# A change to a kernel

A Trainium2 kernel in raw Bass. Each change is traced through the code before it is run; then its result is given, and at the end why.

## The inputs

From the reference program:

~~~python
kernel_name = 'mk_dlrm_tower_d1_rec_r8_52bc2c'
~~~

The reference program's inputs, by name, type and shape:

~~~text
dense_ctx: float32 [2048, 16]
ids: int32 [2048, 32]
tbl_0: float32 [1250, 64]
tbl_1: float32 [1000, 64]
tbl_2: float32 [125000, 64]
tbl_3: float32 [1000, 64]
tbl_4: float32 [125000, 64]
tbl_5: float32 [1250, 64]
tbl_6: float32 [12500, 64]
tbl_7: float32 [125000, 64]
tbl_8: float32 [1000, 64]
tbl_9: float32 [1250, 64]
tbl_10: float32 [1250, 64]
tbl_11: float32 [12500, 64]
tbl_12: float32 [12500, 64]
tbl_13: float32 [1000, 64]
tbl_14: float32 [1250, 64]
tbl_15: float32 [12500, 64]
tbl_16: float32 [12500, 64]
tbl_17: float32 [1000, 64]
tbl_18: float32 [1000, 64]
tbl_19: float32 [12500, 64]
tbl_20: float32 [12500, 64]
tbl_21: float32 [1000, 64]
tbl_22: float32 [12500, 64]
tbl_23: float32 [1000, 64]
tbl_24: float32 [1250, 64]
tbl_25: float32 [1000, 64]
tbl_26: float32 [1250, 64]
tbl_27: float32 [1250, 64]
tbl_28: float32 [1000, 64]
tbl_29: float32 [1250, 64]
tbl_30: float32 [1000, 64]
tbl_31: float32 [1000, 64]
W_top1: float32 [544, 512]
b_top1: float32 [512]
W_top2: float32 [512, 256]
b_top2: float32 [256]
W_top3: float32 [256, 1]
L0_rec_kernels: float32 [496, 64, 64]
~~~

## The kernel

This version passes the check below.

~~~python
from contextlib import ExitStack
import concourse.bass as bass
from concourse import mybir
ALU = mybir.AluOpType
ACT = mybir.ActivationFunctionType
F32 = mybir.dt.float32
F32R = mybir.dt.float32r
I32 = mybir.dt.int32
P = 128
FEATURES = 32
D = 64
BATCH = 2048
DENSE = 16
H1 = 512
H2 = 256
CHUNK = 512
CHUNKS = BATCH // CHUNK
TILES = CHUNK // P
ROWS = FEATURES // 2
UNITS = [(m, a) for m in range(ROWS) for a in range(m + 1)]
NU = len(UNITS)
NB = NU // 2
LEFT = FEATURES - 1
KGROUPS = sum(2 * m + 1 for m in range(ROWS))
KBLOCK = 4
KBLOCKS = KGROUPS // KBLOCK
KCOLS = KBLOCK * P
KSLOTS = 4
GSLOTS = 4
XSLOTS = 4
TSLOTS = 3
PSLOTS = 4
AHEAD = 2
ZGROUPS = 64
ZBANKS = -(-2 * NU // ZGROUPS)
Z_LAST_ROWS = 2 * (2 * NU % ZGROUPS) // 4
PAIR_PAD = 32
def unit_at(m, a):
    return m * (m + 1) // 2 + a
def k_groups(u):
    m, a = UNITS[u]
    return [m * m + 2 * a] if a == m else [m * m + 2 * a, m * m + 2 * a + 1]
K_LAST_UNIT = [next(u for u in range(NU) if KBLOCK * b + KBLOCK - 1 in k_groups(u)) for b in range(KBLOCKS)]
TURN_AT = {unit_at(m, 0): m + AHEAD for m in range(ROWS - AHEAD)}
K_SPLIT_AT = {}
for _b in range(KSLOTS, KBLOCKS):
    K_SPLIT_AT.setdefault(K_LAST_UNIT[_b - KSLOTS] + 1, []).append(_b)
def wait(eng, sem, c, per_chunk, n):
    if isinstance(c, int) and c * per_chunk + n <= 0:
        return
    eng.wait_ge(sem, c * per_chunk + n)
def program(nc, ids, dense, tables, kg, w1, w2, columns, y):
    ctx = ExitStack()
    with ctx:
        def sb(name, shape, dt=F32):
            return ctx.enter_context(nc.sbuf_tensor(name, shape, dt))
        def sem(name):
            return ctx.enter_context(nc.semaphore(name))
        x_hi = sb("x_hi", [P, LEFT, CHUNK], F32R)
        x_lo = sb("x_lo", [P, LEFT, CHUNK], F32R)
        x_pair = sb("x_pair", [P, XSLOTS, CHUNK])
        x_rows = sb("x_rows", [P, GSLOTS, TILES, 2 * D])
        k_ring = sb("k_ring", [P, KSLOTS, KCOLS], F32R)
        product = sb("product", [P, PSLOTS, 2, CHUNK])
        w1_sb = sb("w1_sb", [P, ZBANKS, H1])
        w2_sb = sb("w2_sb", [P, H1 // P, H2])
        columns_sb = sb("columns_sb", [P, H1 // P + 2 * (H2 // P)])
        b1_sb, b2_sb, w3_sb = columns_sb[:, 0:4], columns_sb[:, 4:6], columns_sb[:, 6:8]
        z_sb = sb("z_sb", [P, ZBANKS, CHUNK])
        h1_sb = sb("h1_sb", [P, H1 // P, CHUNK])
        h2_sb = sb("h2_sb", [P, H2 // P, CHUNK])
        ident = sb("ident", [P, P])
        selector = sb("selector", [P, 62])
        ids_sb = sb("ids_sb", [P, FEATURES * TILES], I32)
        dense_sb = sb("dense_sb", [P, TILES, PAIR_PAD])
        k_raw = h1_sb
        y_sb = h1_sb[0:1, 0, :]
        ps_t = ctx.enter_context(nc.psum_tensor("ps_t", [P, 2 * TSLOTS, CHUNK], F32))
        ps_z = ctx.enter_context(nc.psum_tensor("ps_z", [P, CHUNK], F32))
        ps_x = ctx.enter_context(nc.psum_tensor("ps_x", [P, CHUNK], F32))
        k_store = nc.dram_tensor("k_store", (P, KGROUPS * P), F32, kind="Internal").ap()
        weights_in = sem("weights_in")
        ones_set = sem("ones_set")
        consts_set = sem("consts_set")
        selector_set = sem("selector_set")
        ids_in = sem("ids_in")
        dense_in = sem("dense_in")
        gathered = [sem(f"gathered{s}") for s in range(GSLOTS)]
        may_gather = sem("may_gather")
        turned = sem("turned")
        hi_ready = sem("hi_ready")
        lo_ready = sem("lo_ready")
        x_ready = sem("x_ready")
        pair_ready = sem("pair_ready")
        k_raw_in = [sem(f"k_raw_in{s}") for s in range(KSLOTS)]
        k_hi_ready = sem("k_hi_ready")
        k_split = sem("k_split")
        k_stored = [sem(f"k_stored{s}") for s in range(KSLOTS)]
        k_loaded = [sem(f"k_loaded{s}") for s in range(KSLOTS)]
        t_ready = sem("t_ready")
        product_ready = sem("product_ready")
        sums_done = sem("sums_done")
        dense_free = sem("dense_free")
        z_copied = sem("z_copied")
        h1_summed = sem("h1_summed")
        h1_ready = sem("h1_ready")
        h2_summed = sem("h2_summed")
        h2_ready = sem("h2_ready")
        y_summed = sem("y_summed")
        y_ready = sem("y_ready")
        y_stored = sem("y_stored")
        WEIGHTS = 3 * 16
        block = ctx.enter_context(nc.Block())
        @block.sync
        def _(sp):
            for b in range(KBLOCKS + 2):
                if b < KBLOCKS:
                    if b >= KSLOTS:
                        sp.wait_ge(k_split, b - KSLOTS + 1)
                    for half in range(2):
                        sp.dma_start(k_raw[half * D:half * D + D, b % KSLOTS, :],
                                     kg[:, b * KCOLS:(b + 1) * KCOLS]).then_inc(k_raw_in[b % KSLOTS], 16)
                if b == 1:
                    sp.dma_start(w1_sb[:], w1.rearrange("(k p) n -> p k n", p=P)).then_inc(weights_in, 16)
                    sp.dma_start(w2_sb[:], w2.rearrange("(k p) n -> p k n", p=P)).then_inc(weights_in, 16)
                    sp.dma_start(columns_sb[:], columns).then_inc(weights_in, 16)
                if b >= 2:
                    o = b - 2
                    sp.wait_ge(k_split, o + 1)
                    sp.dma_start(k_store[:, o * KCOLS:(o + 1) * KCOLS],
                                 k_ring[:, o % KSLOTS, :].bitcast(F32)).then_inc(k_stored[o % KSLOTS], 16)
            for s in range(KSLOTS):
                sp.wait_ge(k_stored[s], 16 * (KBLOCKS // KSLOTS))
            with sp.Fori(1, CHUNKS) as c:
                for b in range(KBLOCKS):
                    if b < KSLOTS:
                        wait(sp, t_ready, c - 1, NU, K_LAST_UNIT[KBLOCKS + b - KSLOTS] + 1)
                    else:
                        wait(sp, t_ready, c, NU, K_LAST_UNIT[b - KSLOTS] + 1)
                    sp.dma_start(k_ring[:, b % KSLOTS, :].bitcast(F32),
                                 k_store[:, b * KCOLS:(b + 1) * KCOLS]).then_inc(k_loaded[b % KSLOTS], 16)
        @block.gpsimd
        def _(pool):
            nc.gpsimd.memset(ident[:], 1.0).then_inc(ones_set, 1)
            pool.wait_ge(ones_set, 1)
            nc.gpsimd.affine_select(out=ident[:], in_=ident[:], compare_op=ALU.is_equal, fill=0.0, base=0,
                                    pattern=[[-1, P]], channel_multiplier=1).then_inc(consts_set, 1)
            pool.wait_ge(consts_set, 1)
            with pool.Fori(0, CHUNKS) as c:
                pool.dma_start(ids_sb[:], ids[bass.ds(c * P, P), :]).then_inc(ids_in, 16)
                pool.wait_ge(ids_in, c * 16 + 16)
                pool.sem_inc(may_gather, 1)
                for m in range(ROWS):
                    if m >= GSLOTS:
                        pool.wait_ge(turned, c * ROWS + m - GSLOTS + 1)
                        pool.sem_inc(may_gather, 1)
                    for f in (2 * m, 2 * m + 1):
                        for t in range(TILES):
                            n = f * TILES + t
                            at = (f % 2) * D
                            nc.gpsimd.indirect_dma_start(
                                x_rows[:, m % GSLOTS, t, at:at + D], None, tables[f],
                                bass.IndirectOffsetOnAxis(ap=ids_sb[:, n:n + 1], axis=0),
                            ).then_inc(gathered[m % GSLOTS], 16)
                pool.wait_ge(dense_free, c + 1)
                pool.dma_start(dense_sb[:, :, Z_LAST_ROWS:Z_LAST_ROWS + DENSE],
                               dense[bass.ds(c * P, P), :].rearrange("p (t k) -> p t k", k=DENSE),
                               ).then_inc(dense_in, 16)
                pool.wait_ge(turned, c * ROWS + ROWS)
        def chunk_tensor(pe, c, first):
            def turn(m):
                uses = ROWS // GSLOTS
                wait(pe, gathered[m % GSLOTS], c, 32 * TILES * uses, 32 * TILES * (m // GSLOTS + 1))
                wait(pe, pair_ready, c, ROWS, m)
                for t in range(TILES):
                    ins = pe.transpose(ps_x[:, t * P:(t + 1) * P], x_rows[:, m % GSLOTS, t, :], ident[:])
                ins.then_inc(turned, 1)
            def stage1(u):
                m, a = UNITS[u]
                if u >= TSLOTS:
                    wait(pe, product_ready, c, NU, u - TSLOTS + 1)
                elif u == 0 and not first:
                    wait(pe, product_ready, c, NU, 0)
                    wait(pe, h1_ready, c, H1 // P, 0)
                    wait(pe, h2_ready, c, H2 // P, 0)
                if a == m:
                    wait(pe, x_ready, c, LEFT, 2 * m + 1)
                elif a == m - 1:
                    wait(pe, x_ready, c, LEFT, 2 * m)
                for g, k in enumerate(k_groups(u)):
                    b, at = divmod(k, KBLOCK)
                    if at == 0:
                        if first:
                            pe.wait_ge(k_split, b + 1)
                        else:
                            wait(pe, k_loaded[b % KSLOTS], c - 1, 16 * (KBLOCKS // KSLOTS),
                                 16 * (b // KSLOTS + 1))
                    weights = k_ring[:, b % KSLOTS, at * P:(at + 1) * P]
                    bank = ps_t[:, 2 * (u % TSLOTS) + g, :]
                    pe.matmul(bank, weights, x_hi[:, 2 * a + g, :], start=True, stop=False)
                    ins = pe.matmul(bank, weights, x_lo[:, 2 * a + g, :], start=False, stop=True)
                ins.then_inc(t_ready, 1)
            def stage2(n):
                wait(pe, product_ready, c, NU, 2 * n + 2)
                bank, at = divmod(4 * n, ZGROUPS)
                if at == 0:
                    wait(pe, z_copied, c, ZBANKS, bank)
                    if n == 0 and not first:
                        wait(pe, y_ready, c, 1, 0)
                pair = at // 4
                for k in range(4):
                    u, g = 2 * n + k // 2, k % 2
                    m, a = UNITS[u]
                    moving = x_pair[:, m % XSLOTS, :] if a == m and g == 1 else product[:, u % PSLOTS, g, :]
                    ins = pe.matmul(ps_z[32 * k:32 * k + 32, :], selector[:, 30 - 2 * pair:62 - 2 * pair],
                                    moving, start=(pair == 0),
                                    stop=(pair == ZGROUPS // 4 - 1 or (n == NB - 1 and k > 0)))
                ins.then_inc(sums_done, 1)
            def mlp():
                wait(pe, dense_in, c, 16, 16)
                for t in range(TILES):
                    ins = pe.matmul(ps_z[0:32, t * P:(t + 1) * P], dense_sb[:, t, :], ident[:],
                                    start=False, stop=(t == TILES - 1))
                ins.then_inc(dense_free, 1)
                if first:
                    pe.wait_ge(weights_in, WEIGHTS)
                wait(pe, product_ready, c, NU, NU)
                for n in range(H1 // P):
                    for k in range(ZBANKS):
                        if n == 0:
                            wait(pe, z_copied, c, ZBANKS, k + 1)
                        ins = pe.matmul(ps_t[:, n, :], w1_sb[:, k, n * P:(n + 1) * P], z_sb[:, k, :],
                                        start=(k == 0), stop=(k == ZBANKS - 1))
                    ins.then_inc(h1_summed, 1)
                for n in range(H2 // P):
                    for k in range(H1 // P):
                        wait(pe, h1_ready, c, H1 // P, k + 1)
                        ins = pe.matmul(ps_t[:, H1 // P + n, :], w2_sb[:, k, n * P:(n + 1) * P],
                                        h1_sb[:, k, :], start=(k == 0), stop=(k == H1 // P - 1))
                    ins.then_inc(h2_summed, 1)
                for k in range(H2 // P):
                    wait(pe, h2_ready, c, H2 // P, k + 1)
                    ins = pe.matmul(ps_z[0:1, :], w3_sb[:, k:k + 1], h2_sb[:, k, :],
                                    start=(k == 0), stop=(k == H2 // P - 1))
                ins.then_inc(y_summed, 1)
            for m in range(AHEAD):
                turn(m)
            for u in range(NU):
                if u in TURN_AT:
                    turn(TURN_AT[u])
                stage1(u)
                if u % 2 == 1 and u >= 3:
                    stage2((u - 3) // 2)
            stage2(NB - 1)
            mlp()
        @block.tensor
        def _(pe):
            pe.wait_ge(consts_set, 1)
            pe.wait_ge(selector_set, 3)
            chunk_tensor(pe, 0, True)
            with pe.Fori(1, CHUNKS) as c:
                chunk_tensor(pe, c, False)
        def chunk_vector(dve, c, first):
            def split_x(m):
                for f in range(2 * m, min(2 * m + 2, LEFT)):
                    lanes = slice((f % 2) * D, (f % 2) * D + D)
                    wait(dve, hi_ready, c, LEFT, f + 1)
                    dve.tensor_tensor(x_lo[lanes, f, :], x_pair[lanes, m % XSLOTS, :], x_hi[lanes, f, :],
                                      ALU.subtract).then_inc(lo_ready, 1)
            def split_k(b):
                dve.wait_ge(k_hi_ready, b + 1)
                dve.tensor_tensor(k_ring[D:P, b % KSLOTS, :], k_raw[D:P, b % KSLOTS, :],
                                  k_ring[D:P, b % KSLOTS, :], ALU.subtract).then_inc(k_split, 1)
            def multiply(u):
                m, a = UNITS[u]
                wait(dve, t_ready, c, NU, u + 1)
                if a == 0:
                    wait(dve, pair_ready, c, ROWS, m + 1)
                if u >= PSLOTS:
                    wait(dve, sums_done, c, NB, (u - PSLOTS) // 2 + 1)
                elif u == 0 and not first:
                    wait(dve, sums_done, c, NB, 0)
                slot = 2 * (u % TSLOTS)
                right = x_pair[:, m % XSLOTS, :]
                if a == m:
                    ins = dve.tensor_tensor(product[:, u % PSLOTS, 0, :], ps_t[:, slot, :], right, ALU.mult)
                else:
                    ins = dve.tensor_tensor(product[:, u % PSLOTS, :, :], ps_t[:, slot:slot + 2, :],
                                            x_pair[:, m % XSLOTS:m % XSLOTS + 1, :].to_broadcast([P, 2, CHUNK]),
                                            ALU.mult)
                ins.then_inc(product_ready, 1)
            if first:
                for b in range(KSLOTS):
                    split_k(b)
            for m in range(AHEAD):
                split_x(m)
            for u in range(NU):
                multiply(u)
                if first:
                    for b in K_SPLIT_AT.get(u, []):
                        split_k(b)
                if u in TURN_AT:
                    split_x(TURN_AT[u])
        @block.vector
        def _(dve):
            dve.memset(selector[:], 0.0).then_inc(selector_set, 1)
            dve.memset(dense_sb[:], 0.0).then_inc(dense_free, 1)
            dve.wait_ge(selector_set, 1)
            dve.memset(selector[0:D, 30:31], 1.0).then_inc(selector_set, 1)
            dve.memset(selector[D:P, 31:32], 1.0).then_inc(selector_set, 1)
            chunk_vector(dve, 0, True)
            with dve.Fori(1, CHUNKS) as c:
                chunk_vector(dve, c, False)
        def chunk_scalar(act, c, first):
            def copy_x(m):
                wait(act, turned, c, ROWS, m + 1)
                if m >= XSLOTS:
                    last = unit_at(m - XSLOTS, m - XSLOTS)
                    wait(act, product_ready, c, NU, last + 1)
                    wait(act, sums_done, c, NB, last // 2 + 1)
                elif m == 0 and not first:
                    wait(act, product_ready, c, NU, 0)
                    wait(act, sums_done, c, NB, 0)
                pair = x_pair[:, m % XSLOTS, :]
                act.copy(pair, ps_x[:]).then_inc(pair_ready, 1)
                wait(act, pair_ready, c, ROWS, m + 1)
                features = range(2 * m, min(2 * m + 2, LEFT))
                own = [slice((f % 2) * D, (f % 2) * D + D) for f in features]
                other = [slice((1 - f % 2) * D, (1 - f % 2) * D + D) for f in features]
                for f, lanes in zip(features, own):
                    act.copy(x_hi[lanes, f, :], pair[lanes, :]).then_inc(hi_ready, 1)
                for f, lanes, far in zip(features, own, other):
                    act.copy(x_hi[far, f, :], pair[lanes, :])
                for f, lanes, far in zip(features, own, other):
                    wait(act, lo_ready, c, LEFT, f + 1)
                    act.copy(x_lo[far, f, :], x_lo[lanes, f, :]).then_inc(x_ready, 1)
            def round_k(b):
                wait(act, k_raw_in[b % KSLOTS], 0, 0, 32 * (b // KSLOTS + 1))
                if b >= KSLOTS:
                    act.wait_ge(t_ready, K_LAST_UNIT[b - KSLOTS] + 1)
                    act.wait_ge(k_stored[b % KSLOTS], 16 * (b // KSLOTS))
                act.copy(k_ring[:, b % KSLOTS, :], k_raw[:, b % KSLOTS, :]).then_inc(k_hi_ready, 1)
            def copy_z(k):
                if k < ZBANKS - 1:
                    wait(act, sums_done, c, NB, (k + 1) * ZGROUPS // 4)
                else:
                    wait(act, dense_free, c, 1, 2)
                act.copy(z_sb[:, k, :], ps_z[:]).then_inc(z_copied, 1)
            if first:
                for b in range(KSLOTS):
                    round_k(b)
            for m in range(AHEAD):
                copy_x(m)
            for u in range(NU):
                if first:
                    for b in K_SPLIT_AT.get(u, []):
                        round_k(b)
                if u in TURN_AT:
                    copy_x(TURN_AT[u])
                if u % (ZGROUPS // 2) == 2 and u > ZGROUPS // 2:
                    copy_z(u // (ZGROUPS // 2) - 1)
            copy_z(ZBANKS - 1)
            if first:
                act.wait_ge(weights_in, WEIGHTS)
            else:
                wait(act, y_stored, c, 16, 0)
            for n in range(H1 // P):
                wait(act, h1_summed, c, H1 // P, n + 1)
                act.activation(h1_sb[:, n, :], ps_t[:, n, :], ACT.Relu, bias=b1_sb[:, n:n + 1]).then_inc(h1_ready, 1)
            for n in range(H2 // P):
                wait(act, h2_summed, c, H2 // P, n + 1)
                act.activation(h2_sb[:, n, :], ps_t[:, H1 // P + n, :], ACT.Relu,
                               bias=b2_sb[:, n:n + 1]).then_inc(h2_ready, 1)
            wait(act, y_summed, c, 1, 1)
            act.copy(y_sb, ps_z[0:1, :]).then_inc(y_ready, 1)
            wait(act, y_ready, c, 1, 1)
            act.dma_start(y[:, bass.ds(c * CHUNK, CHUNK)], y_sb).then_inc(y_stored, 16)
        @block.scalar
        def _(act):
            chunk_scalar(act, 0, True)
            with act.Fori(1, CHUNKS) as c:
                chunk_scalar(act, c, False)
            act.wait_ge(y_stored, 16 * CHUNKS)
def pair_index(i, j):
    return i * (FEATURES - 1) - i * (i - 1) // 2 + j - i - 1
def kernel(**inputs):
    import numpy as np
    import concourse.bacc as bacc
    from concourse.bass_utils import run_bass_kernel_spmd
    k = np.asarray(inputs["L0_rec_kernels"])
    kg = np.zeros((D, KGROUPS, 2, D), k.dtype)
    w1 = np.asarray(inputs["W_top1"])
    w1_rows = np.zeros((ZBANKS * P, H1), w1.dtype)
    for u, (m, a) in enumerate(UNITS):
        for g in range(2):
            n = 2 * u + g
            row = (n // ZGROUPS) * P + (n % 4) * 32 + 2 * ((n % ZGROUPS) // 4)
            for half in range(2):
                i, j = 2 * a + g, 2 * m + half
                if a == m and g == 1:
                    w1_rows[row + half] = w1[j]
                elif i < j:
                    kg[:, k_groups(u)[g], half] = k[pair_index(i, j)]
                    w1_rows[row + half] = w1[FEATURES + pair_index(i, j)]
    dense_row = (ZBANKS - 1) * P + Z_LAST_ROWS
    w1_rows[dense_row:dense_row + DENSE] = w1[-DENSE:]
    ids = np.asarray(inputs["ids"]).reshape(CHUNKS, TILES, P, FEATURES).transpose(0, 2, 3, 1)
    dense = np.asarray(inputs["dense_ctx"]).reshape(CHUNKS, TILES, P, DENSE).transpose(0, 2, 1, 3)
    columns = np.concatenate([np.asarray(inputs[n]).reshape(-1, P) for n in ("b_top1", "b_top2", "W_top3")]).T
    arrays = {
        "ids": np.ascontiguousarray(ids).reshape(CHUNKS * P, FEATURES * TILES),
        "dense": np.ascontiguousarray(dense).reshape(CHUNKS * P, TILES * DENSE),
        "kg": kg.reshape(D, KGROUPS * P),
        "w1": w1_rows,
        "w2": np.asarray(inputs["W_top2"]),
        "columns": np.ascontiguousarray(columns),
    }
    for f in range(FEATURES):
        arrays[f"tbl_{f}"] = np.asarray(inputs[f"tbl_{f}"])
    nc = bacc.Bacc("TRN2", target_bir_lowering=False, num_devices=1)
    ap = {n: nc.dram_tensor(n, v.shape, mybir.dt.from_np(v.dtype), kind="ExternalInput").ap()
          for n, v in arrays.items()}
    y = nc.dram_tensor("y", (1, BATCH), F32, kind="ExternalOutput").ap()
    program(nc, ap["ids"], ap["dense"], [ap[f"tbl_{f}"] for f in range(FEATURES)], ap["kg"],
            ap["w1"], ap["w2"], ap["columns"], y)
    result = run_bass_kernel_spmd(nc, [arrays], core_ids=[0])
    return result.results[0]["y"].reshape(BATCH, 1)
~~~

## The check

Each version is built for the chip and then run in the instruction-level simulator with its race detector on. The run must end, and the outputs must be finite and agree with the reference within bounds. A version can fail by a data race, a semaphore race, a deadlock, NaN or inf, wrong values, a read of memory that it has not written, or a refusal by the build. The simulator fills memory that was never written with NaN and refuses most reads of bytes that still belong to an earlier tile.

## Change 1, to the kernel above

~~~diff
--- before.py
+++ after.py
@@ -30,7 +30,6 @@
 XSLOTS = 4
 TSLOTS = 3
 PSLOTS = 4
-AHEAD = 2
 ZGROUPS = 64
 ZBANKS = -(-2 * NU // ZGROUPS)
 Z_LAST_ROWS = 2 * (2 * NU % ZGROUPS) // 4
@@ -41,7 +40,26 @@
     m, a = UNITS[u]
     return [m * m + 2 * a] if a == m else [m * m + 2 * a, m * m + 2 * a + 1]
 K_LAST_UNIT = [next(u for u in range(NU) if KBLOCK * b + KBLOCK - 1 in k_groups(u)) for b in range(KBLOCKS)]
-TURN_AT = {unit_at(m, 0): m + AHEAD for m in range(ROWS - AHEAD)}
+MLP_STEPS = ("h1 first", "h1 second", "h2", "y")
+MLP_AT = {0: "h1 first", 2: "h1 second", 6: "h2", 9: "y"}
+def chunk_order(first):
+    order = [("turn", 0)] if first else [("turn", 0), ("turn", 1)]
+    for u, (m, a) in enumerate(UNITS):
+        if first:
+            turn = m + 1 if a == max(0, m - 3) else ROWS
+        else:
+            turn = m + 2 if a == 0 else ROWS
+            if u in MLP_AT:
+                order.append(("mlp", MLP_AT[u]))
+        if turn < ROWS:
+            order.append(("turn", turn))
+        order.append(("unit", u))
+        if u % 2 == 1 and u >= 3:
+            order.append(("sum", (u - 3) // 2))
+    return order + [("sum", NB - 1), ("dense", 0)]
+def psum_slots(first):
+    users = [e for e in chunk_order(first) if e[0] in ("unit", "mlp")]
+    return {e: (n % TSLOTS, users[n - TSLOTS] if n >= TSLOTS else None) for n, e in enumerate(users)}
 K_SPLIT_AT = {}
 for _b in range(KSLOTS, KBLOCKS):
     K_SPLIT_AT.setdefault(K_LAST_UNIT[_b - KSLOTS] + 1, []).append(_b)
@@ -168,6 +186,7 @@
                                ).then_inc(dense_in, 16)
                 pool.wait_ge(turned, c * ROWS + ROWS)
         def chunk_tensor(pe, c, first):
+            slots = psum_slots(first)
             def turn(m):
                 uses = ROWS // GSLOTS
                 wait(pe, gathered[m % GSLOTS], c, 32 * TILES * uses, 32 * TILES * (m // GSLOTS + 1))
@@ -175,14 +194,24 @@
                 for t in range(TILES):
                     ins = pe.transpose(ps_x[:, t * P:(t + 1) * P], x_rows[:, m % GSLOTS, t, :], ident[:])
                 ins.then_inc(turned, 1)
+            def slot_free(user):
+                slot, before = slots[user]
+                if before is None:
+                    wait(pe, product_ready, c, NU, 0)
+                elif before[0] == "unit":
+                    wait(pe, product_ready, c, NU, before[1] + 1)
+                elif before[1] == "h1 first":
+                    wait(pe, h1_ready, c, H1 // P, 2 - H1 // P)
+                elif before[1] == "h1 second":
+                    wait(pe, h1_ready, c, H1 // P, 0)
+                elif before[1] == "h2":
+                    wait(pe, h2_ready, c, H2 // P, 0)
+                else:
+                    wait(pe, y_ready, c, 1, 0)
+                return slot
             def stage1(u):
                 m, a = UNITS[u]
-                if u >= TSLOTS:
-                    wait(pe, product_ready, c, NU, u - TSLOTS + 1)
-                elif u == 0 and not first:
-                    wait(pe, product_ready, c, NU, 0)
-                    wait(pe, h1_ready, c, H1 // P, 0)
-                    wait(pe, h2_ready, c, H2 // P, 0)
+                slot = slot_free(("unit", u))
                 if a == m:
                     wait(pe, x_ready, c, LEFT, 2 * m + 1)
                 elif a == m - 1:
@@ -196,7 +225,7 @@
                             wait(pe, k_loaded[b % KSLOTS], c - 1, 16 * (KBLOCKS // KSLOTS),
                                  16 * (b // KSLOTS + 1))
                     weights = k_ring[:, b % KSLOTS, at * P:(at + 1) * P]
-                    bank = ps_t[:, 2 * (u % TSLOTS) + g, :]
+                    bank = ps_t[:, 2 * slot + g, :]
                     pe.matmul(bank, weights, x_hi[:, 2 * a + g, :], start=True, stop=False)
                     ins = pe.matmul(bank, weights, x_lo[:, 2 * a + g, :], start=False, stop=True)
                 ins.then_inc(t_ready, 1)
@@ -205,8 +234,6 @@
                 bank, at = divmod(4 * n, ZGROUPS)
                 if at == 0:
                     wait(pe, z_copied, c, ZBANKS, bank)
-                    if n == 0 and not first:
-                        wait(pe, y_ready, c, 1, 0)
                 pair = at // 4
                 for k in range(4):
                     u, g = 2 * n + k // 2, k % 2
@@ -216,51 +243,62 @@
                                     moving, start=(pair == 0),
                                     stop=(pair == ZGROUPS // 4 - 1 or (n == NB - 1 and k > 0)))
                 ins.then_inc(sums_done, 1)
-            def mlp():
+            def add_dense():
                 wait(pe, dense_in, c, 16, 16)
                 for t in range(TILES):
                     ins = pe.matmul(ps_z[0:32, t * P:(t + 1) * P], dense_sb[:, t, :], ident[:],
                                     start=False, stop=(t == TILES - 1))
                 ins.then_inc(dense_free, 1)
-                if first:
-                    pe.wait_ge(weights_in, WEIGHTS)
-                wait(pe, product_ready, c, NU, NU)
-                for n in range(H1 // P):
+            for what, n in chunk_order(first):
+                if what == "turn":
+                    turn(n)
+                elif what == "unit":
+                    stage1(n)
+                elif what == "sum":
+                    stage2(n)
+                elif what == "mlp":
+                    mlp_tensor(pe, c - 1, n, slot_free((what, n)))
+                else:
+                    add_dense()
+        def mlp_tensor(pe, c, step, slot):
+            if step in ("h1 first", "h1 second"):
+                for bank in range(2):
+                    n = bank + 2 * (step == "h1 second")
                     for k in range(ZBANKS):
                         if n == 0:
                             wait(pe, z_copied, c, ZBANKS, k + 1)
-                        ins = pe.matmul(ps_t[:, n, :], w1_sb[:, k, n * P:(n + 1) * P], z_sb[:, k, :],
-                                        start=(k == 0), stop=(k == ZBANKS - 1))
+                        ins = pe.matmul(ps_t[:, 2 * slot + bank, :], w1_sb[:, k, n * P:(n + 1) * P],
+                                        z_sb[:, k, :], start=(k == 0), stop=(k == ZBANKS - 1))
                     ins.then_inc(h1_summed, 1)
+            elif step == "h2":
                 for n in range(H2 // P):
                     for k in range(H1 // P):
-                        wait(pe, h1_ready, c, H1 // P, k + 1)
-                        ins = pe.matmul(ps_t[:, H1 // P + n, :], w2_sb[:, k, n * P:(n + 1) * P],
+                        if n == 0:
+                            wait(pe, h1_ready, c, H1 // P, k + 1)
+                        ins = pe.matmul(ps_t[:, 2 * slot + n, :], w2_sb[:, k, n * P:(n + 1) * P],
                                         h1_sb[:, k, :], start=(k == 0), stop=(k == H1 // P - 1))
                     ins.then_inc(h2_summed, 1)
+            else:
                 for k in range(H2 // P):
                     wait(pe, h2_ready, c, H2 // P, k + 1)
-                    ins = pe.matmul(ps_z[0:1, :], w3_sb[:, k:k + 1], h2_sb[:, k, :],
+                    ins = pe.matmul(ps_t[0:1, 2 * slot, :], w3_sb[:, k:k + 1], h2_sb[:, k, :],
                                     start=(k == 0), stop=(k == H2 // P - 1))
                 ins.then_inc(y_summed, 1)
-            for m in range(AHEAD):
-                turn(m)
-            for u in range(NU):
-                if u in TURN_AT:
-                    turn(TURN_AT[u])
-                stage1(u)
-                if u % 2 == 1 and u >= 3:
-                    stage2((u - 3) // 2)
-            stage2(NB - 1)
-            mlp()
         @block.tensor
         def _(pe):
             pe.wait_ge(consts_set, 1)
             pe.wait_ge(selector_set, 3)
             chunk_tensor(pe, 0, True)
+            pe.wait_ge(weights_in, WEIGHTS)
             with pe.Fori(1, CHUNKS) as c:
                 chunk_tensor(pe, c, False)
+            pe.wait_ge(product_ready, CHUNKS * NU)
+            for slot, step in enumerate(MLP_STEPS):
+                if slot >= TSLOTS:
+                    pe.wait_ge(h1_ready, CHUNKS * (H1 // P))
+                mlp_tensor(pe, CHUNKS - 1, step, slot % TSLOTS)
         def chunk_vector(dve, c, first):
+            slots = psum_slots(first)
             def split_x(m):
                 for f in range(2 * m, min(2 * m + 2, LEFT)):
                     lanes = slice((f % 2) * D, (f % 2) * D + D)
@@ -280,7 +318,7 @@
                     wait(dve, sums_done, c, NB, (u - PSLOTS) // 2 + 1)
                 elif u == 0 and not first:
                     wait(dve, sums_done, c, NB, 0)
-                slot = 2 * (u % TSLOTS)
+                slot = 2 * slots[("unit", u)][0]
                 right = x_pair[:, m % XSLOTS, :]
                 if a == m:
                     ins = dve.tensor_tensor(product[:, u % PSLOTS, 0, :], ps_t[:, slot, :], right, ALU.mult)
@@ -292,15 +330,20 @@
             if first:
                 for b in range(KSLOTS):
                     split_k(b)
-            for m in range(AHEAD):
-                split_x(m)
-            for u in range(NU):
-                multiply(u)
-                if first:
-                    for b in K_SPLIT_AT.get(u, []):
+            turned_pairs = []
+            for what, n in chunk_order(first):
+                if what == "unit":
+                    while turned_pairs and turned_pairs[0] <= UNITS[n][0]:
+                        split_x(turned_pairs.pop(0))
+                    multiply(n)
+                if what in ("unit", "mlp"):
+                    while turned_pairs:
+                        split_x(turned_pairs.pop(0))
+                if what == "turn":
+                    turned_pairs.append(n)
+                elif what == "unit" and first:
+                    for b in K_SPLIT_AT.get(n, []):
                         split_k(b)
-                if u in TURN_AT:
-                    split_x(TURN_AT[u])
         @block.vector
         def _(dve):
             dve.memset(selector[:], 0.0).then_inc(selector_set, 1)
@@ -312,6 +355,7 @@
             with dve.Fori(1, CHUNKS) as c:
                 chunk_vector(dve, c, False)
         def chunk_scalar(act, c, first):
+            slots = psum_slots(first)
             def copy_x(m):
                 wait(act, turned, c, ROWS, m + 1)
                 if m >= XSLOTS:
@@ -349,37 +393,45 @@
             if first:
                 for b in range(KSLOTS):
                     round_k(b)
-            for m in range(AHEAD):
-                copy_x(m)
-            for u in range(NU):
-                if first:
-                    for b in K_SPLIT_AT.get(u, []):
+            for what, n in chunk_order(first):
+                if what == "turn":
+                    copy_x(n)
+                elif what == "unit" and first:
+                    for b in K_SPLIT_AT.get(n, []):
                         round_k(b)
-                if u in TURN_AT:
-                    copy_x(TURN_AT[u])
-                if u % (ZGROUPS // 2) == 2 and u > ZGROUPS // 2:
-                    copy_z(u // (ZGROUPS // 2) - 1)
-            copy_z(ZBANKS - 1)
-            if first:
-                act.wait_ge(weights_in, WEIGHTS)
+                elif what == "sum" and (n + 1) % (ZGROUPS // 4) == 0:
+                    copy_z((n + 1) // (ZGROUPS // 4) - 1)
+                elif what == "mlp":
+                    mlp_scalar(act, c - 1, n, slots[(what, n)][0])
+                elif what == "dense":
+                    copy_z(ZBANKS - 1)
+                    if not first:
+                        wait(act, y_stored, c, 16, 0)
+        def mlp_scalar(act, c, step, slot):
+            if step in ("h1 first", "h1 second"):
+                for bank in range(2):
+                    n = bank + 2 * (step == "h1 second")
+                    wait(act, h1_summed, c, H1 // P, n + 1)
+                    act.activation(h1_sb[:, n, :], ps_t[:, 2 * slot + bank, :], ACT.Relu,
+                                   bias=b1_sb[:, n:n + 1]).then_inc(h1_ready, 1)
+            elif step == "h2":
+                for n in range(H2 // P):
+                    wait(act, h2_summed, c, H2 // P, n + 1)
+                    act.activation(h2_sb[:, n, :], ps_t[:, 2 * slot + n, :], ACT.Relu,
+                                   bias=b2_sb[:, n:n + 1]).then_inc(h2_ready, 1)
             else:
-                wait(act, y_stored, c, 16, 0)
-            for n in range(H1 // P):
-                wait(act, h1_summed, c, H1 // P, n + 1)
-                act.activation(h1_sb[:, n, :], ps_t[:, n, :], ACT.Relu, bias=b1_sb[:, n:n + 1]).then_inc(h1_ready, 1)
-            for n in range(H2 // P):
-                wait(act, h2_summed, c, H2 // P, n + 1)
-                act.activation(h2_sb[:, n, :], ps_t[:, H1 // P + n, :], ACT.Relu,
-                               bias=b2_sb[:, n:n + 1]).then_inc(h2_ready, 1)
-            wait(act, y_summed, c, 1, 1)
-            act.copy(y_sb, ps_z[0:1, :]).then_inc(y_ready, 1)
-            wait(act, y_ready, c, 1, 1)
-            act.dma_start(y[:, bass.ds(c * CHUNK, CHUNK)], y_sb).then_inc(y_stored, 16)
+                wait(act, y_summed, c, 1, 1)
+                act.copy(y_sb, ps_t[0:1, 2 * slot, :]).then_inc(y_ready, 1)
+                wait(act, y_ready, c, 1, 1)
+                act.dma_start(y[:, bass.ds(c * CHUNK, CHUNK)], y_sb).then_inc(y_stored, 16)
         @block.scalar
         def _(act):
             chunk_scalar(act, 0, True)
+            act.wait_ge(weights_in, WEIGHTS)
             with act.Fori(1, CHUNKS) as c:
                 chunk_scalar(act, c, False)
+            for slot, step in enumerate(MLP_STEPS):
+                mlp_scalar(act, CHUNKS - 1, step, slot % TSLOTS)
             act.wait_ge(y_stored, 16 * CHUNKS)
 def pair_index(i, j):
     return i * (FEATURES - 1) - i * (i - 1) // 2 + j - i - 1
~~~

### Trace

**Step 1. Hunks in order.**
- Constants: `AHEAD` and `TURN_AT` go. `MLP_STEPS`, `MLP_AT`, `chunk_order` and `psum_slots` arrive.
- `chunk_tensor`: `slot_free` replaces the fixed `u % TSLOTS` waits (`product_ready`, `h1_ready`, `h2_ready`). `stage1` banks come from `slot`.
- `stage2`: the `y_ready` wait goes.
- `mlp` splits into `add_dense` and `mlp_tensor`, which runs for `c - 1` inside chunk c. y moves from `ps_z` to `ps_t`.
- `@block.tensor`: `weights_in` wait after chunk 0, plus a tail MLP.
- `chunk_vector`: slots from the table, and `turned_pairs` decides when `split_x` runs.
- `chunk_scalar`: follows `chunk_order`. `copy_z` sits at sums, `y_stored` is waited at "dense", and `mlp_scalar` is added.
- `@block.scalar`: `weights_in` wait and a tail.

**Step 2. Does every turn, sum and z copy occur once?** ROWS=16, NU=136, NB=68, ZBANKS=5.
- First chunk: turn 0, then m+1 at `a == max(0, m - 3)`: m=0 gives 1, m=3 (a=0) gives 4, m=4 (a=1) gives 5, m=14 (a=11) gives 15, m=15 gives 16 and is dropped.
- Later chunks: turns 0 and 1, then m+2 at a=0, up to 15.
- Sums: u=3 gives 0, u=135 gives 66, then 67.
- `(n + 1) % 16 == 0` holds at n=15, 31, 47, 63, giving z copies 0..3; "dense" gives copy 4. All complete.

**Step 3. The slot table for later chunks.** Users in order: h1 first(0), u0(1), u1(2), h1 second(0, after h1 first), u2(1, u0), u3(2, u1), u4(0, h1 second), u5(1, u2), h2(2, u3), u6(0, u4), u7(1, u5), u8(2, h2), y(0, u6), u9(1, u7), u10(2, u8), u11(0, y). The first three wait `product_ready >= c*136`; the last users of the previous chunk are all units, so every bank has been read. Vector, tensor and scalar code build the same table. In chunk 0 only units are users, so slots are u%3 as before.

**Step 4. Are the `slot_free` values one chunk off?** The MLP inside chunk c belongs to c-1. After it, `h1_ready` totals 4c, `h2_ready` 2c, `y_ready` c. The code waits 4c-2 for "h1 first", 4c for "h1 second", 2c for "h2" and c for "y". At c=1 these are 2, 4, 2, 1; at c=3 they are 10, 12, 6, 3. Each is the exact count of reads of that slot, so the off-by-one question gets a negative answer.

**Step 5. Can tensor and scalar work block each other in a later chunk?** At c=1 the scalar order is copy_x(0), copy_x(1), h1 first, copy_x(2), copy_x(3), h1 second, copy_x(4), h2, copy_x(5), y, copy_x(6).
- copy_x(0) needs `lo_ready`. Vector code flushes pairs 0 and 1 at the first "mlp" entry, before multiply(0), so it is served.
- copy_x(2) waits for split_x(2), after multiply(0). That needs stage1(0), which needs `x_ready` 31c+1 from copy_x(0).
- copy_x(3) waits on multiply(1), needing stage1(1) with `x_ready` 31c+2. Available.
- Tensor "h1 second" needs h1_ready 4c-2, produced before copy_x(2).
- copy_x(4) needs sums_done 68c+1, sum 0, after unit 3. Unit 3 needs product 1, and the sum needs products 0 and 1. No need for anything later on scalar.
- h2 needs h1_ready 4c, given before copy_x(4). y needs `h2_ready`, given before copy_x(5). u11 needs y_ready c, before copy_x(6).

No cycle.

**Step 6. First chunk with later turns.** Vector: at unit 0, turned_pairs=[0,1], so `turned_pairs[0] <= 0` runs split_x(0), then multiply(0), then split_x(1). copy_x(1) waits on that. stage1(0) needs only `x_ready` 1, and unit 2 (1,1) needs 3, after copy_x(1). For pair m at unit (m,0), copy_x(m) was at row m-1, so multiply's pair wait is served by an earlier entry.

**Step 7. Copy order changed against `round_k`.** Scalar now does copy_x before round_k at the same unit; vector does multiply, split_x, split_k, the same swap. Does multiply(n) need block b being rounded at n? `K_LAST_UNIT[b-4] = n-1`, so unit n lies in block b-3, already split. copy_x(t) needs a sum no later than u = last+3 with last=unit_at(t-4,t-4). For t=4, n=6 and that sum is at u=3. No dependence on block b.

**Step 8. z copies.** copy_z(0) waits for sums_done 68c+16 at sum 15, reached after stage1(33), which needs `product_ready` 136c+31. Earlier scalar entries suffice. Sum 16 waits z_copied 5c+1. `z_sb[:, 0, :]` is overwritten there; the previous chunk's h1 matmuls were already seen through `h1_summed` 4c. Closed.

**Step 9. Removed `y_ready` wait at sum 0.** y no longer uses `ps_z`, and `z_copied >= 5c` remains, so the previous z bank has been read.

**Step 10. The aliases on `h1_sb`.** `k_raw` is read by split_k on vector in chunk 0. The first h1 write comes in chunk 1 after h1_summed, which follows product_ready 136, which follows every split_k on the same vector stream; the raw DMAs were awaited by round_k. `y_sb` overwrites row 0 after both h2_summed counts, via y_summed. The y DMA of chunk c-1 is awaited by `wait(act, y_stored, c, 16, 0)`, value 16c, before chunk c+1 or the tail writes h1. `h2_sb` is rewritten only after `y_summed`.

**Step 11. Does any reader outrun weights or h1?** Tensor and scalar both wait `weights_in` 48 before the loop. h2 keeps the h1_ready waits only for n==0; n==1 follows them in the same stream. h1 n>0 likewise follows the z waits.

**Step 12. Tail.** product_ready 544, slots 0, 1, 2, 0. y waits h1_ready 16, so both h1 banks of slot 0 have been read. Scalar uses the same `slot % TSLOTS`. y offsets: (c-1)*512 gives 0, 512, 1024 in the loop, then 1536. The final `y_stored` 64 matches four stores.

**Step 13. PSUM legality.** y writes one partition of one 2 KiB bank with start at k=0. The Trainium skill's PSUM page says such a first matmul clears written-bits over the bank in the quadrants written; no other open group lives in that bank, since each slot is exclusively held. Scalar and vector reads of one slot belong to different users of it, and `slot_free` puts the second user's matmuls, and so its read, after the first user's read. The same page asks for guarding by bank, which `slot_free` does.

**Step 14. Dense path.** dense_free is 1 from memset plus one per chunk; copy_z(4) waits c+2 and the pool c+1, both unchanged.

**Step 15. Weighing.** No fault was found. The riskiest new access is u11 writing the banks of slot 0 after y was read from there; `wait(pe, y_ready, c, 1, 0)` closes it. The y store beside the next h1 write is closed by the `y_stored` wait at "dense". The forecast is that the version passes, with small doubt left for scheduling subtleties.

Verdict before the run: it passes the check (chance of passing: 90 in 100).

### Result

The version passed the check.

## Why change 1 passed

A near version deadlocked:

~~~text
DeadlockException: Deadlock detected!
simulate(): machine quiescent with 17 timeline(s) still parked — deadlock:
  core 0 I-1127: parked on SemWait { wait: SyncWait { sync_type: semaphore, id: 114, ant_name: Some("x_ready"), wait_mode: sem_ge_imm, wait_value: Some(1), wait_reg: None }, receive_overhead_ns: 12 }
  core 0 I-4060: parked on SemWait { wait: SyncWait { sync_type: semaphore, id: 130, ant_name: Some("t_ready"), wait_mode: sem_ge_imm, wait_value: Some(1), wait_reg: None }, receive_overhead_ns: 11 }
[cut]
~~~

From that version to this one:

~~~diff
--- before.py
+++ after.py
@@ -334,8 +334,7 @@
             for what, n in chunk_order(first):
                 if what == "unit":
+                    while turned_pairs and turned_pairs[0] <= UNITS[n][0]:
+                        split_x(turned_pairs.pop(0))
                     multiply(n)
-                    if first:
-                        for b in K_SPLIT_AT.get(n, []):
-                            split_k(b)
                 if what in ("unit", "mlp"):
                     while turned_pairs:
@@ -343,4 +342,7 @@
                 if what == "turn":
                     turned_pairs.append(n)
+                elif what == "unit" and first:
+                    for b in K_SPLIT_AT.get(n, []):
+                        split_k(b)
         @block.vector
         def _(dve):
@@ -404,8 +406,8 @@
                 elif what == "dense":
                     copy_z(ZBANKS - 1)
+                    if not first:
+                        wait(act, y_stored, c, 16, 0)
         def mlp_scalar(act, c, step, slot):
             if step in ("h1 first", "h1 second"):
-                if step == "h1 first":
-                    wait(act, y_stored, c, 16, 0)
                 for bank in range(2):
                     n = bank + 2 * (step == "h1 second")
~~~

The easiest place to break is the first chunk's start on Vector. `chunk_order(True)` gives turn 0, turn 1, unit 0, so `turned_pairs` is [0, 1] with no "mlp" entry to flush it. `stage1(0)` needs `x_ready` 1, which `copy_x(0)` raises only after `lo_ready` from `split_x(0)`. The line `while turned_pairs and turned_pairs[0] <= UNITS[n][0]:` runs that split before `multiply(0)`.

The near version lacked it: `multiply(0)` waited for `t_ready` 1, and the split stood behind it. The message shows both waits, `x_ready` at 1 and `t_ready` at 1. That I-1127 is `stage1(0)` and I-4060 is `multiply(0)` is likely; the message names no engine.

The moved `split_k` matters too. At unit 3 of the first chunk, `copy_x(3)` precedes `round_k(4)` on Scalar. With `split_k(4)` ahead of `split_x(3)` on Vector, each would wait for the other through `k_hi_ready` 5 and `lo_ready`. The near version would have met this next; not run alone. The passing order puts `split_k` after the flush.

The deciding rule comes from the code: each engine's stream runs in order, so a wait must not stand before the increment that its own producer needs.

The trace in hindsight. The forecast was right. Step 6 decided it: in the first chunk `turned_pairs=[0,1]`, and `split_x(0)` runs before `multiply(0)`. Step 7 noted the matching order of `split_x` before `split_k`, though it did not spell out the cycle at unit 3 that the other order would make. No step rested on left-out lines. The result settles the doubt left over scheduling for the simulator only; chip behaviour was not run.

To carry over. When work on several in-order engines is driven from one shared order list, trace the first units of each variant of the list, and check on every engine that deferred work is issued before the wait that depends on it.
